# A change to a kernel

A Trainium2 kernel in raw Bass. Each change is traced through the code before it is run; then its result is given, and at the end why.

## The inputs

From the reference program:

~~~python
kernel_name = 'mk_seq_postln_d1_jaxref_r8_83b021'
~~~

The reference program's inputs, by name, type and shape:

~~~text
L0_attn_embeddings: float32 [8, 512, 128]
L0_attn_W_Q: float32 [128, 128]
L0_attn_W_K: float32 [128, 128]
L0_attn_W_V: float32 [128, 128]
L0_ffn_gate_w: float32 [128, 8]
L0_ffn_gate_b: float32 [8]
L0_ffn_w1: float32 [8, 128, 512]
L0_ffn_b1: float32 [8, 512]
L0_ffn_w2: float32 [8, 512, 128]
L0_ffn_b2: float32 [8, 128]
L0_ffn_ln_g: float32 [128]
L0_ffn_ln_b: float32 [128]
~~~

## The kernel

This version passes the check below. Parts that the changes do not touch are left out, as marked.

~~~python
from contextlib import ExitStack
import concourse.bass as bass
from concourse import mybir
F32 = mybir.dt.float32
F16 = mybir.dt.float16
BF16 = mybir.dt.bfloat16
I32 = mybir.dt.int32
U32 = mybir.dt.uint32
U8 = mybir.dt.uint8
ALU = mybir.AluOpType
ACT = mybir.ActivationFunctionType
AX = mybir.AxisListType
P = 128
GROUPS = (3, 5)
UNROLL = 8
LAG = 2
TEMPERATURE = 0.9
EPS = 1e-5
WSCALE = 64.0
MASKED = -1e30
RSQRT_MAGIC = float(0x5F3759DF)
def moe_block(nc, emb, W_Q, W_K, W_V, gate_w, gate_b, w1, b1, w2, b2, ln_g, ln_b, out):
    B, S, D = emb.shape
    E, _, F = w1.shape
    TB = S // P
    NT = B * TB
    N = NT * P
    FC = F // P
    TOPK = 2
    SCALE = float(D) ** -0.5
# ... lines 31 to 37 left out
    J = sum(group_tiles)
    PREFILL = J // B
    assert J % B == 0
    ROW = D + 2
    GATE, BACK = D, D + 1
    slots = nc.dram_tensor("slots", [J * P, ROW], F32, kind="Internal").ap()
    returned = nc.dram_tensor("returned", [TOPK * N + J * P, D], F32, kind="Internal").ap()
    ctx = ExitStack()
    with ctx:
        def sb(name, shape, dt=F32):
            return ctx.enter_context(nc.sbuf_tensor(name, shape, dt))
        def sem(name):
            return ctx.enter_context(nc.semaphore(name))
# ... lines 51 to 54 left out
        before = sb("before", [P, P], F16)
# ... lines 56 to 68 left out
        OFF = [P * i * (i + 1) // 2 for i in range(TB + 1)]
        probs = sb("probs", [P, OFF[TB]])
        probsT = sb("probsT", [P, OFF[TB]])
        negmax = sb("negmax", [P, NT])
        rowsum = sb("rowsum", [P, NT])
        rinv = sb("rinv", [P, TB])
        z = sb("z", [P, TB, D])
        stats = sb("stats", [P, TB, 6])
        moments = sb("moments", [P, TB, 2])
        rstd = sb("rstd", [P, TB])
        var, square = sb("var", [P, TB]), sb("square", [P, TB])
        xn = sb("xn", [P, TB, D])
        xnT = sb("xnT", [P, S])
        x1 = sb("x1", [P, NT, D])
        gw = sb("gw", [P, E])
        gb = sb("gb", [P, E])
        lng = sb("lng", [P, D])
        lnb = sb("lnb", [P, D])
        logits = sb("logits", [P, TB, E])
# ... lines 88 to 93 left out
        NG = max(GROUPS) * TB * TOPK
        total = sb("total", [P, NG, E])
        running = sb("running", [P, NG, E])
        place = sb("place", [P, NG, E])
# ... lines 98 to 103 left out
        HB = 4
# ... lines 105 to 107 left out
        rows = sb("rows", [P, TOPK, NT, ROW])
        W = 2 * F
        wf = sb("wf", [P, W])
        PART = 2 * W + P
        experts = sb("experts", [P, E * PART], F16)
        BW, LO = F + D, 32
        bias_f = sb("bias_f", [LO + E, BW])
        bias_t = sb("bias_t", [LO + E, BW], F16)
        bias = sb("bias", [P, BW], F16)
# ... lines 117 to 124 left out
        SETS = [(0, group_b0[1] * TB, 0), (group_b0[1] * TB, mid, 1), (mid, NT, 1)]
# ... lines 126 to 130 left out
        bank = [ctx.enter_context(nc.psum_tensor(f"bank{i}", [P, 512], F32)) for i in range(8)]
        A0, A1, S01, S2, S3, T0, T1, O = bank
# ... lines 133 to 141 left out
        ew_loaded = sem("ew_loaded")
        prefilled = sem("prefilled")
        wT_psum, wT_ready = sem("wT_psum"), sem("wT_ready")
        m_psum, m_ready = sem("m_psum"), sem("m_ready")
        xT_psum, xT_ready = sem("xT_psum"), sem("xT_ready")
        g_psum, g_ready = sem("g_psum"), sem("g_ready")
        v_psum, v_ready = sem("v_psum"), sem("v_ready")
        scores_psum, negmax_ready = sem("scores_psum"), sem("negmax_ready")
        probs_ready = sem("probs_ready")
        pT_psum, pT_act, pT_dve = sem("pT_psum"), sem("pT_act"), sem("pT_dve")
        attn_psum, attn_read = sem("attn_psum"), sem("attn_read")
        dve_step = sem("dve_step")
        xn_ready, xnT_psum, xnT_ready = sem("xn_ready"), sem("xnT_psum"), sem("xnT_ready")
        halves_ready, x1_kept = sem("halves_ready"), sem("x1_kept")
        x1b_ready = sem("x1b_ready")
        rows_copied = [sem(f"rows_copied{g}") for g in range(len(GROUPS))]
        logits_psum, logits_read = sem("logits_psum"), sem("logits_read")
        chosen_ready = sem("chosen_ready")
        route_psum, route_read = sem("route_psum"), sem("route_read")
        egap_ready = sem("egap_ready")
        dispatch_ready = sem("dispatch_ready")
        dispatched = [sem(f"dispatched{g}") for g in range(len(GROUPS))]
        ws_ready = sem("ws_ready")
# ... lines 165 to 175 left out
        moments_ready, normed = sem("moments_ready"), sem("normed")
        scaled, summed = sem("scaled"), sem("summed")
        res_ready, stored = sem("res_ready"), sem("stored")
        NCONST = 14
        UNITS = 3
        UNIT = [(0, 1), (2,), (3,)]
        block = ctx.enter_context(nc.Block())
        emb_t = emb.rearrange("b (t p) d -> b p t d", p=P)
        out_t = out.rearrange("b (t p) d -> b p t d", p=P)
        def chunks(e, low):
            return experts[:, bass.ds(e * PART, 2 * W)].rearrange("p (c k d) -> p c k d", k=2, d=P)[:, :, low, :]
        @block.sync
        def _(sp):
            def batch(x, b):
                return x[b] if isinstance(b, int) else x[bass.ds(b, 1)].rearrange("a p t d -> (a p) t d")
            def copies(b, group):
                tiles = bass.ds(b * TB, TB)
                sp.wait_ge(xn_ready, b + 1)
                sp.dma_start(x1[:, tiles, :], xn[:]).then_inc(x1_kept, 16)
                sp.wait_ge(halves_ready, b + 1)
                sp.dma_start(rows[:, 1, tiles, 0:D], rows[:, 0, tiles, 0:D]).then_inc(rows_copied[group], 16)
            def load_x_in(b):
                sp.wait_ge(xT_psum, b)
                sp.dma_start(x_in[:], batch(emb_t, b)).then_inc(x_in_loaded, 16)
            def load_x_res(b):
                sp.wait_ge(attn_read, b)
                sp.dma_start(x_res[:], batch(emb_t, b)).then_inc(x_res_loaded, 16)
            def beside_step(b, group):
                load_x_in(b + 2)
                copies(b - 1, group)
                load_x_res(b + 1)
# ... lines 207 to 228 left out
            for g in range(len(GROUPS)):
                sp.wait_ge(dispatched[g], 16 * TOPK * GROUPS[g] * TB)
                i0, i1 = group_first[g] // UNROLL, (group_first[g] + group_tiles[g]) // UNROLL
                def slot_loads(i, first=False):
                    if not first:
                        sp.wait_ge(meta_loaded, 16 * i)
# ... lines 235 to 238 left out
                    for s in range(UNROLL):
# ... lines 240 to 242 left out
                        elif s >= HB:
                            sp.wait_ge(slotT_psum, s - HB + 1)
                        sp.dma_start(slot_x[:, s % HB, :], slots[bass.ds(first_slot + s * P, P), 0:D]).then_inc(slot_loaded[s % HB], 16)
                if i0 == 0:
                    slot_loads(0, first=True)
# ... lines 248 to 264 left out
        def _(pe):
            def transpose_x(b):
                pe.wait_ge(x_in_loaded, (b + 1) * 16)
                if not isinstance(b, int) or b:
                    pe.wait_ge(v_ready, b)
                for t in range(TB):
                    m = nc.tensor.transpose(A0[:, t * P:(t + 1) * P], x_in[:, t, :], ident[:])
                m.then_inc(xT_psum, 1)
            def project_g(b):
                pe.wait_ge(xT_ready, b + 1)
                nc.tensor.matmul(A0[:], mqk[:], xT[:], start=True, stop=True).then_inc(g_psum, 1)
            def project_v(b):
                pe.wait_ge(g_ready, b + 1)
                for t in range(TB):
                    m = nc.tensor.matmul(A0[:, t * P:(t + 1) * P], xT[:, t * P:(t + 1) * P], wv[:], start=True, stop=True)
                m.then_inc(v_psum, 1)
            def scores(b):
                pe.wait_ge(g_ready, b + 1)
                if not isinstance(b, int) or b:
                    pe.wait_ge(probs_ready, b * UNITS)
                for u in range(UNITS):
                    for i in UNIT[u]:
                        nc.tensor.matmul(score[i], gT[:, i * P:(i + 1) * P], xT[:, 0:(i + 1) * P], start=True, stop=False)
                        m = nc.tensor.matmul(score[i][:, i * P:(i + 1) * P], ident_b[:], mask[:], start=False, stop=True)
                    m.then_inc(scores_psum, 1)
            def transpose_probs(b, u):
                bk = (T0, T1, T0)[u]
                pe.wait_ge(probs_ready, b * UNITS + (u + 1))
                if u == 2:
                    pe.wait_ge(pT_act, b * 2 + 1)
                elif u == 0:
                    if not isinstance(b, int) or b:
                        pe.wait_ge(pT_act, b * 2)
                elif not isinstance(b, int) or b:
                    pe.wait_ge(pT_dve, b)
                o0 = OFF[UNIT[u][0]]
                for i in UNIT[u]:
                    for j in range(i + 1):
                        o = OFF[i] + j * P
                        m = nc.tensor.transpose(bk[:, o - o0:o - o0 + P], probs[:, o:o + P], ident[:])
                m.then_inc(pT_psum, 1)
            def weigh_values(b, u):
                if u == 1:
                    pe.wait_ge(pT_dve, b + 1)
                else:
                    pe.wait_ge(pT_act, b * 2 + (1 if u == 0 else 2))
                if u == 0:
                    pe.wait_ge(v_ready, b + 1)
                    if not isinstance(b, int) or b:
                        pe.wait_ge(attn_read, b)
                for i in UNIT[u]:
                    for j in range(i + 1):
                        o = OFF[i] + j * P
                        m = nc.tensor.matmul(O[:, i * P:(i + 1) * P], probsT[:, o:o + P], v[:, j, :],
                                             start=(j == 0), stop=(j == i))
                if u == UNITS - 1:
                    m.then_inc(attn_psum, 1)
            def transpose_xn(b):
                pe.wait_ge(xn_ready, b + 1)
                if not isinstance(b, int) or b:
                    pe.wait_ge(logits_read, b)
                for t in range(TB):
                    m = nc.tensor.transpose(A1[:, t * P:(t + 1) * P], xn[:, t, :], ident[:])
                m.then_inc(xnT_psum, 1)
            def gate(b):
                pe.wait_ge(xnT_ready, b + 1)
                for t in range(TB):
                    m = nc.tensor.matmul(A1[:, t * E:(t + 1) * E], xnT[:, t * P:(t + 1) * P], gw[:], start=True, stop=True)
                m.then_inc(logits_psum, 1)
            def step(b, first=False, last=False, routed=False):
                if not last:
                    transpose_x(b + 1)
                transpose_probs(b, 0)
                if routed:
                    pe.wait_ge(route_read, 1)
                transpose_probs(b, 1)
                if not last:
                    project_g(b + 1)
                weigh_values(b, 0)
                transpose_probs(b, 2)
                weigh_values(b, 1)
                if not first:
                    transpose_xn(b - 1)
                weigh_values(b, 2)
                if not first:
                    gate(b - 1)
                if not last:
                    project_v(b + 1)
                    scores(b + 1)
            def prefix_sums(g):
                last_b = group_b0[g] + GROUPS[g]
                pe.wait_ge(chosen_ready, last_b)
                pe.wait_ge(pT_dve, min(last_b + 2, B))
                t0, n = group_b0[g] * TB, GROUPS[g] * TB
                picked = chosen[:, :, t0:t0 + n, :].rearrange("p k t e -> p k (t e)")
                w = TOPK * n * E
                halves = (T1, O)
                if g:
                    pe.wait_ge(attn_read, last_b)
                else:
                    pe.wait_ge(attn_read, last_b + 2)
                nc.tensor.matmul(halves[0][:, 0:w].rearrange("p (k c) -> p k c", k=TOPK), before[:], picked, start=True, stop=True)
                nc.tensor.matmul(halves[1][:, 0:w].rearrange("p (k c) -> p k c", k=TOPK), ones_h[:], picked, start=True, stop=True).then_inc(route_psum, 1)
            pe.wait_ge(const_ready, NCONST)
            pe.wait_ge(w_loaded, 48)
# ... lines 370 to 379 left out
            ROUTE_AT = group_b0[1] + 2
# ... lines 381 to 392 left out
            pe.wait_ge(bias_ready, 5)
            pe.wait_ge(dispatch_ready, 2)
            pe.wait_ge(logits_read, B)
            def transpose_slots(i, s):
                pe.wait_ge(slot_loaded[s % HB], i * (UNROLL // HB * 16) + (s // HB + 1) * 16)
                src = slot_x[:, s % HB, :].bitcast(F16)
                dst = psT[s % 2][:, 0:P].bitcast(F16)
                for k in range(2):
                    m = nc.tensor.transpose(dst[:, k * P:(k + 1) * P], src[:, k * D:(k + 1) * D], ident_h[:])
                m.then_inc(slotT_psum, 1)
            def of_expert(col, n, offset):
                return experts[:].bitcast(U8)[:, 2 * col:][:, bass.ds(offset, 2 * n)].bitcast(F16)
            def expand(i, s, e):
                pe.wait_ge(slotT_ready, i * UNROLL + (s + 1))
                xh, xl = slot_xT[:, s % 2, 0:P], slot_xT[:, s % 2, P:2 * P]
                picked = of_expert(2 * W, P, e)
                for c in range(FC):
                    o = psH[s % 2][:, c * P:(c + 1) * P]
                    high, low = of_expert(2 * c * P, P, e), of_expert((2 * c + 1) * P, P, e)
                    nc.tensor.matmul(o, high, xh, start=True, stop=False)
                    nc.tensor.matmul(o, high, xl, start=False, stop=False)
                    nc.tensor.matmul(o, low, xh, start=False, stop=False)
                    m = nc.tensor.matmul(o, bias[:, c * P:(c + 1) * P], picked, start=False, stop=True)
                m.then_inc(h_psum, 1)
            def contract(j, s, e):
                pe.wait_ge(h_split, j + 1)
                both, main = psY[s % HB][:, 0:2 * D], psY[s % HB][:, 0:D]
                for c in range(FC):
                    col, rows_c = 2 * (F + c * D), slice(c * P, (c + 1) * P)
                    if c == FC - 1:
                        nc.tensor.matmul(main, of_expert(2 * W, P, e), bias[:, F:BW], start=False, stop=False)
                        nc.tensor.matmul(main, hl[:, s % HB, rows_c], of_expert(col, D, e), start=False, stop=False)
                    m = nc.tensor.matmul(both, hh[:, s % HB, rows_c], of_expert(col, 2 * D, e), start=(c == 0), stop=(c == FC - 1))
                    if c < FC - 1:
                        nc.tensor.matmul(main, hl[:, s % HB, rows_c], of_expert(col, D, e), start=False, stop=False)
                m.then_inc(y_psum, 1)
            def expert_numbers(first, n):
                _, e = nc.values_load_multi_w_load_instructions(expert_of[0:1, bass.ds(first, n)],
                                                                engines=[mybir.EngineType.PE], min_val=0, max_val=E - 1,
                                                                skip_runtime_bounds_check_because="assign() computes 0 .. E - 1")
                return [pe.snap(x * (2 * PART)) for x in e]
            def body(i, last=False):
                e = expert_numbers(i * UNROLL, UNROLL + LAG)
                for s in range(UNROLL):
                    if s < UNROLL - 1:
                        transpose_slots(i, s + 1)
                    elif not last:
                        transpose_slots(i + 1, 0)
                    if not isinstance(i, int) or i or s >= LAG:
                        contract(i * UNROLL + s - LAG, (s - LAG) % UNROLL, e[s])
                    expand(i, s, e[s + LAG])
# ... lines 444 to 452 left out
        def _(act):
            def copy_g(b):
                act.wait_ge(g_psum, b + 1)
                nc.scalar.activation(gT[:], A0[:], ACT.Copy).then_inc(g_ready, 1)
            def copy_v(b):
                act.wait_ge(v_psum, b + 1)
                nc.scalar.activation(v[:].rearrange("p t d -> p (t d)"), A0[:], ACT.Copy).then_inc(v_ready, 1)
            def copy_xnT(b):
                act.wait_ge(xnT_psum, b + 1)
                nc.scalar.activation(xnT[:], A1[:], ACT.Copy).then_inc(xnT_ready, 1)
            def copy_probsT(b, u):
                act.wait_ge(pT_psum, b * UNITS + (u + 1))
                a, n = OFF[UNIT[u][0]], OFF[UNIT[u][-1] + 1] - OFF[UNIT[u][0]]
                nc.scalar.activation(probsT[:, a:a + n], T0[:, 0:n], ACT.Copy).then_inc(pT_act, 1)
            def exponentials(b):
                for u in range(UNITS):
                    act.wait_ge(negmax_ready, b * UNITS + (u + 1))
                    for i in UNIT[u]:
                        col = bass.ds(b * TB + i, 1)
                        m = nc.scalar.activation(probs[:, OFF[i]:OFF[i + 1]], score[i], ACT.Exp,
                                                 bias=negmax[:, col], accum_out=rowsum[:, col])
                    m.then_inc(probs_ready, 1)
            def copy_xT(b):
                act.wait_ge(xT_psum, b + 1)
                nc.scalar.activation(xT[:], A0[:], ACT.Copy).then_inc(xT_ready, 1)
            def load_expert(e):
                if not isinstance(e, int) or e:
                    act.wait_ge(wl_ready, e)
                act.dma_start(wf[:, 0:F], w1[bass.ds(e, 1)].rearrange("a p f -> (a p) f")).then_inc(ew_loaded, 16)
                act.dma_start(wf[:, F:W].rearrange("p (c d) -> p c d", c=FC),
                             w2[bass.ds(e, 1)].rearrange("a (c p) d -> p (a c) d", p=P)).then_inc(ew_loaded, 16)
            def prefill(b):
                act.dma_start(slots[bass.ds(b * (PREFILL * P), PREFILL * P), :].rearrange("(j p) w -> p j w", p=P),
                             y[:, bass.ds(b * PREFILL, PREFILL), :]).then_inc(prefilled, 16)
            def weights_high(e):
                act.wait_ge(ws_ready, e + 1)
                nc.scalar.activation(chunks(e, 0), wf[:].rearrange("p (c d) -> p c d", d=P), ACT.Copy).then_inc(wh_ready, 1)
            def step(b, first=False, last=False):
                if not last:
                    copy_xT(b + 1)
                copy_probsT(b, 0)
                if not last:
                    copy_g(b + 1)
                if not first:
                    load_expert(b)
                prefill(b)
                copy_probsT(b, 2)
                if not first:
                    copy_xnT(b - 1)
                if not last:
                    copy_v(b + 1)
                    exponentials(b + 1)
                weights_high(b)
            def gate_exp(g):
                t0, n = group_b0[g] * TB, GROUPS[g] * TB
                act.wait_ge(chosen_ready, group_b0[g] + GROUPS[g])
                nc.scalar.activation(egap[:, t0:t0 + n], gap[:, t0:t0 + n], ACT.Exp,
                                     scale=1.0 / TEMPERATURE).then_inc(egap_ready, 1)
            load_expert(0)
            act.wait_ge(const_ready, NCONST)
            act.wait_ge(wT_psum, 1)
            nc.scalar.activation(wqkT[:], A1[:, 0:2 * P], ACT.Copy).then_inc(wT_ready, 1)
            act.wait_ge(m_psum, 1)
            nc.scalar.activation(mqk[:], A1[:, 2 * P:3 * P], ACT.Copy, scale=SCALE).then_inc(m_ready, 1)
            copy_xT(0)
            copy_g(0)
            copy_v(0)
            exponentials(0)
            step(0, first=True)
            ROUTE_AT = group_b0[1] + 2
            with act.Fori(1, ROUTE_AT) as b:
                step(b)
            gate_exp(0)
            with act.Fori(ROUTE_AT, B - 1) as b:
                step(b)
            step(B - 1, last=True)
            copy_xnT(B - 1)
            gate_exp(1)
            def copy_slots(j, s):
                act.wait_ge(slotT_psum, j + 1)
                nc.scalar.activation(slot_xT[:, s % 2, :], psT[s % 2][:, 0:P].bitcast(F16), ACT.Copy).then_inc(slotT_ready, 1)
            def gelu(j, s):
                act.wait_ge(h_psum, j + 1)
                nc.scalar.activation(h[:, s % 2, :], psH[s % 2][:], ACT.Gelu, scale=1.0 / WSCALE).then_inc(gelu_ready, 1)
            def weigh_low(j, s):
                nc.scalar.activation(y_low[:, s % HB, :], psY[s % HB][:, D:2 * D], ACT.Copy,
                                     scale=slot_meta[:, bass.ds(j, 1), 0:1].rearrange("p a d -> p (a d)")).then_inc(y_low_ready, 1)
            def body(i, last=False):
                act.wait_ge(meta_loaded, (i + 1) * 16)
                for s in range(UNROLL):
                    if s < UNROLL - 1 or not last:
                        copy_slots(i * UNROLL + (s + 1), s + 1)
                    gelu(i * UNROLL + s, s)
                    if not isinstance(i, int) or i or s >= LAG:
                        weigh_low(i * UNROLL + (s - LAG), (s - LAG) % UNROLL)
# ... lines 548 to 552 left out
            for s in range(LAG):
                act.wait_ge(y_psum, J - LAG + s + 1)
                weigh_low(J - LAG + s, (J - LAG + s) % UNROLL)
            def normalise(i, second):
                t0, t1, g = SETS[i]
                act.wait_ge(moments_ready, len(SETS) * second + i + 1)
                for u0, u1 in ((t0, (t0 + t1) // 2), ((t0 + t1) // 2, t1)):
                    for t in range(u0, u1):
                        m = nc.scalar.activation(pair[second][:, t, :], pair[0][:, t, :], ACT.Identity,
                                                 bias=sum_shift[:, t:t + 1], scale=sum_rstd[:, t:t + 1])
                    m.then_inc(res_ready if second else normed, 1)
            for second in (0, 1):
                for i in range(len(SETS)):
                    normalise(i, second)
        @block.vector
        def _(dve):
            chain = [0]
            def link(ins):
                chain[0] += 1
                ins.then_inc(dve_step, 1)
                dve.wait_ge(dve_step, chain[0])
            def maxima(b):
                for u in range(UNITS):
                    dve.wait_ge(scores_psum, b * UNITS + (u + 1))
                    for i in UNIT[u]:
                        m = nc.vector.reduce_max(negmax[:, bass.ds(b * TB + i, 1)], score[i], AX.X, negate=True)
                    m.then_inc(negmax_ready, 1)
            def copy_probsT(b):
                dve.wait_ge(pT_psum, b * UNITS + 2)
                a, n = OFF[2], OFF[3] - OFF[2]
                nc.vector.tensor_copy(probsT[:, a:a + n], T1[:, 0:n]).then_inc(pT_dve, 1)
            def residual(b):
                dve.wait_ge(attn_psum, b + 1)
                nc.vector.reciprocal(rinv[:], rowsum[:, bass.ds(b * TB, TB)])
                dve.drain()
                dve.wait_ge(x_res_loaded, (b + 1) * 16)
                for t in range(TB):
                    m = nc.vector.scalar_tensor_tensor(out=z[:, t, :], in0=O[:, t * P:(t + 1) * P], scalar=rinv[:, t:t + 1],
                                                       in1=x_res[:, t, :], op0=ALU.mult, op1=ALU.add)
                m.then_inc(attn_read, 1)
            def rsqrt_step(i, r, variance, tmp):
                v = nc.vector
                if i == 0:
                    v.tensor_scalar(r.bitcast(I32), variance.bitcast(I32), -0.5, RSQRT_MAGIC, ALU.mult, ALU.add)
                elif i in (1, 5):
                    v.tensor_tensor(tmp, r, r, ALU.mult)
                elif i == 2:
                    v.tensor_tensor(tmp, tmp, variance, ALU.mult)
                elif i == 3:
                    v.scalar_tensor_tensor(out=tmp, in0=tmp, scalar=-10.0 / 3.0, in1=tmp, op0=ALU.add, op1=ALU.mult)
                elif i == 4:
                    v.scalar_tensor_tensor(out=r, in0=tmp, scalar=5.0, in1=r, op0=ALU.add, op1=ALU.mult)
                elif i == 6:
                    v.scalar_tensor_tensor(out=tmp, in0=tmp, scalar=-0.5 * 0.375 ** 3, in1=variance, op0=ALU.mult, op1=ALU.mult)
                else:
                    v.scalar_tensor_tensor(out=r, in0=tmp, scalar=1.5 * 0.375, in1=r, op0=ALU.add, op1=ALU.mult)
            def norm_and_choose(b, norm=True, choose=True):
                v = nc.vector
                c = b - 1
                tiles, ctiles = (bass.ds(x * TB, TB) for x in (b, c))
                if norm:
                    dve.wait_ge(attn_read, b + 1)
                    for t in range(TB):
                        v.bn_stats(stats[:, t, :], z[:, t, :])
                if choose:
                    dve.wait_ge(logits_psum, b)
                    v.tensor_tensor(logits[:], A1[:, 0:TB * E].rearrange("p (t e) -> p t e", t=TB),
                                    gb[:].rearrange("p (a e) -> p a e", a=1).broadcast_to([P, TB, E]), ALU.add).then_inc(logits_read, 1)
                dve.drain()
                if norm:
                    for t in range(TB):
                        v.bn_aggr(moments[:, t, :], stats[:, t, :])
                if choose:
                    for t in range(TB):
                        v.max(top[:, t, :], logits[:, t, :])
                dve.drain()
                if norm:
                    v.tensor_scalar(var[:].rearrange("p (t a) -> p t a", a=1), moments[:, :, 1:2], EPS, None, ALU.add)
                if choose:
                    for t in range(TB):
                        v.max_index(topi[:, t, :], top[:, t, :], logits[:, t, :])
                    v.tensor_tensor(gap[:, ctiles].rearrange("p (t a) -> p t a", a=1), top[:, :, 1:2], top[:, :, 0:1], ALU.subtract)
                dve.drain()
                if norm:
                    rsqrt_step(0, rstd[:], var[:], square[:])
                if choose:
                    for k in range(TOPK):
                        m = v.tensor_tensor(chosen[:, k, ctiles, :],
                                            expert_id[:].rearrange("p (a e) -> p a e", a=1).broadcast_to([P, TB, E]),
                                            topi[:, :, k:k + 1].broadcast_to([P, TB, E]), ALU.is_equal)
                    m.then_inc(chosen_ready, 1)
                if norm:
                    for i in range(1, 8):
                        dve.drain()
                        rsqrt_step(i, rstd[:], var[:], square[:])
                    dve.drain()
                    if not isinstance(b, int) or b:
                        dve.wait_ge(xnT_psum, b)
                        dve.wait_ge(x1_kept, b * 16)
                    for t in range(TB):
                        m = v.tensor_scalar(xn[:, t, :], z[:, t, :], moments[:, t, 0:1], rstd[:, t:t + 1],
                                            ALU.subtract, ALU.mult)
                    m.then_inc(xn_ready, 1)
                    dve.drain()
                    halves = rows[:].bitcast(F16)
                    v.tensor_copy(halves[:, 0, tiles, 0:D], xn[:])
                    dve.drain()
                    v.tensor_tensor(halves[:, 0, tiles, D:2 * D], xn[:], halves[:, 0, tiles, 0:D], ALU.subtract).then_inc(halves_ready, 1)
            def step(b, first=False, last=False):
                copy_probsT(b)
                residual(b)
                if not last:
                    maxima(b + 1)
                norm_and_choose(b, choose=not first)
            def split_biases():
                dve.wait_ge(bias_loaded, 64)
                v, low = nc.vector, slice(LO, LO + E)
                v.tensor_scalar(bias_f[low, :], bias_f[low, :], WSCALE, None, ALU.mult).then_inc(bias_ready, 1)
                v.tensor_scalar(bias[0:E, :], bias_f[0:E, :], WSCALE, None, ALU.mult).then_inc(bias_ready, 1)
                dve.wait_ge(bias_ready, 2)
                v.tensor_copy(bias_t[low, :], bias_f[low, :]).then_inc(bias_ready, 1)
                dve.wait_ge(bias_ready, 3)
                v.tensor_tensor(bias[low, :], bias_f[low, :], bias_t[low, :], ALU.subtract).then_inc(bias_ready, 2)
            def assign(g):
                t0, n = group_b0[g] * TB, GROUPS[g] * TB
                m, w = TOPK * n, TOPK * n * E
                dve.wait_ge(route_psum, g + 1)
                pre, tot = T1[:, 0:w], O[:, 0:w]
                flat = lambda x: x[:, 0:m, :].rearrange("p m e -> p (m e)")
                nc.vector.tensor_copy(flat(place), pre)
                link(nc.vector.tensor_copy(flat(total), tot))
                nc.vector.memset(rinv[0:1, 0:1], 0.0).then_inc(route_read, 1)
                for e in range(E):
                    ins = nc.vector.tensor_tensor_scan(running[:, 0:m, e], ones[:, 0:m], total[:, 0:m, e], 0.0,
                                                       ALU.mult, ALU.add)
                link(ins)
                link(nc.vector.tensor_scalar(padded_i[:], running[:, m - 1, :], float(P - 1), None, ALU.add))
                link(nc.vector.tensor_scalar(padded_i[:], padded_i[:], -P, None, ALU.bitwise_and))
                link(nc.vector.tensor_copy(padded[:], padded_i[:]))
                link(nc.vector.tensor_tensor_scan(ends[:], ones[:, 0:E], padded[:], 0.0, ALU.mult, ALU.add))
                link(nc.vector.tensor_tensor(base[:], ends[:], padded[:], ALU.subtract))
                link(nc.vector.tensor_tensor(flat(place), flat(place), flat(running), ALU.add))
                link(nc.vector.tensor_tensor(flat(place), flat(place), flat(total), ALU.subtract))
                link(nc.vector.tensor_tensor(place[:, 0:m, :], place[:, 0:m, :],
                                             base[:].rearrange("p (a e) -> p a e", a=1).broadcast_to([P, m, E]), ALU.add))
                for k in range(TOPK):
                    ins = nc.vector.tensor_tensor(place[:, k * n:(k + 1) * n, :], place[:, k * n:(k + 1) * n, :],
                                                  chosen[:, k, t0:t0 + n, :], ALU.mult)
                link(ins)
                link(nc.vector.tensor_reduce(slot_f[:, 0:m], place[:, 0:m, :], AX.X, ALU.add))
                link(nc.vector.tensor_scalar(slot_of[:, g, 0:m], slot_f[:, 0:m], float(group_first[g] * P), None, ALU.add))
                nt = group_tiles[g]
                link(nc.vector.tensor_tensor(passed[:, 0:nt, :],
                                             tile_start[:, 0:nt].rearrange("p (t a) -> p t a", a=1).broadcast_to([1, nt, E]),
                                             ends[0:1, :].rearrange("p (a e) -> p a e", a=1).broadcast_to([1, nt, E]), ALU.is_ge))
                link(nc.vector.tensor_reduce(passed_n[:, 0:nt], passed[:, 0:nt, :], AX.X, ALU.add))
                j0 = LAG + group_first[g]
                link(nc.vector.tensor_scalar(expert_of[:, j0:j0 + nt], passed_n[:, 0:nt], float(E - 1), None, ALU.min))
                dve.wait_ge(egap_ready, g + 1)
                link(nc.vector.tensor_scalar(p1[:, t0:t0 + n], egap[:, t0:t0 + n], WSCALE, WSCALE, ALU.mult, ALU.add))
                link(nc.vector.reciprocal(p1[:, t0:t0 + n], p1[:, t0:t0 + n]))
                col = lambda k: rows[:, k, t0:t0 + n, GATE]
                nc.vector.tensor_copy(col(0), p1[:, t0:t0 + n])
                link(nc.vector.tensor_tensor(col(1), p1[:, t0:t0 + n], egap[:, t0:t0 + n], ALU.mult))
                nc.vector.memset(rinv[0:1, 0:1], 0.0).then_inc(dispatch_ready, 1)
            nc.vector.memset(ones[:], 1.0).then_inc(ones_ready, 1)
            dve.wait_ge(ones_ready, 1)
            dve.wait_ge(small_loaded, 64)
            dve.wait_ge(const_ready, NCONST)
            maxima(0)
            ROUTE_AT = group_b0[1] + 2
            split_biases()
            step(0, first=True)
            with dve.Fori(1, ROUTE_AT) as b:
                step(b)
            assign(0)
            with dve.Fori(ROUTE_AT, B - 1) as b:
                step(b)
            step(B - 1, last=True)
            norm_and_choose(B, norm=False)
            assign(1)
            def split(i, s):
                dve.wait_ge(gelu_ready, i * UNROLL + (s + 1))
                nc.vector.tensor_copy(hh[:, s % HB, :], h[:, s % 2, :])
                dve.drain()
                nc.vector.tensor_tensor(hl[:, s % HB, :], h[:, s % 2, :], hh[:, s % HB, :], ALU.subtract).then_inc(h_split, 1)
            def weigh(j, s):
                tile = bass.ds(j, 1)
                flat = "p a d -> p (a d)"
                dve.wait_ge(y_low_ready, j + 1)
                nc.vector.scalar_tensor_tensor(out=y[:, tile, 0:D].rearrange(flat), in0=psY[s % HB][:, 0:D],
                                               scalar=slot_meta[:, tile, 0:1].rearrange(flat), in1=y_low[:, s % HB, :],
                                               op0=ALU.mult, op1=ALU.add).then_inc(y_ready, 1)
            def body(i):
                dve.wait_ge(meta_loaded, (i + 1) * 16)
                for s in range(UNROLL):
                    split(i, s)
                    if not isinstance(i, int) or i or s >= LAG:
                        weigh(i * UNROLL + (s - LAG), (s - LAG) % UNROLL)
# ... lines 752 to 756 left out
            def set_moments(i, second):
# ... lines 758 to 771 left out
                nc.vector.scalar_tensor_tensor(out=sum_shift[:, t0:t1].rearrange(one, a=1), in0=sum_moments[:, t0:t1, 0:1], scalar=-1.0,
                                               in1=rstd_.rearrange(one, a=1), op0=ALU.mult, op1=ALU.mult).then_inc(moments_ready, 1)
            for i, (t0, t1, g) in enumerate(SETS):
                dve.wait_ge(pair_loaded[i], 16 * TOPK)
# ... lines 776 to 782 left out
        def _(pool):
# ... lines 784 to 801 left out
            g.iota(tile_start[:], [[P, max(group_tiles)]], base=0, channel_multiplier=0,
                   allow_small_or_imprecise_dtypes=True).then_inc(const_ready, 1)
            g.iota(rows[:, :, :, BACK].bitcast(I32), [[N, TOPK], [P, NT]], base=0, channel_multiplier=1).then_inc(const_ready, 1)
            g.memset(y[:], 0.0).then_inc(made, 1)
            pool.wait_ge(made, 4)
            g.iota(y[:, :, BACK].bitcast(I32), [[P, J]], base=TOPK * N, channel_multiplier=1).then_inc(const_ready, 1)
            g.memset(expert_of[:], 0).then_inc(const_ready, 1)
            g.memset(bias[:], 0.0).then_inc(const_ready, 1)
            by_expert = experts[:].rearrange("p (e m) -> p e m", e=E)[:, :, 2 * W:PART]
            g.memset(by_expert, 0.0).then_inc(made, 1)
# ... lines 812 to 817 left out
            def split_weights(e):
                pool.wait_ge(ew_loaded, e * 32 + 32)
                g.tensor_tensor(wf[:], wf[:], wscale[:].broadcast_to([P, W]), ALU.mult).then_inc(ws_ready, 1)
                pool.wait_ge(wh_ready, e + 1)
                g.tensor_tensor(chunks(e, 1), wf[:].rearrange("p (c d) -> p c d", d=P), chunks(e, 0), ALU.subtract).then_inc(wl_ready, 1)
            def dispatch(gr, t0, t1):
                n = GROUPS[gr] * TB
                for t in range(t0, t1):
                    for k in range(TOPK):
                        c = k * n + t
                        g.indirect_dma_start(slots, bass.IndirectOffsetOnAxis(ap=slot_of[:, gr, c:c + 1], axis=0),
                                             rows[:, k, group_b0[gr] * TB + t, :], None).then_inc(dispatched[gr], 16)
            split_first = group_b0[1] + 2
            with pool.Fori(0, split_first) as e:
                split_weights(e)
            parts = E - split_first
            for i in range(parts):
                split_weights(split_first + i)
                if i == 0:
                    pool.wait_ge(dispatch_ready, 1)
                    pool.wait_ge(prefilled, 16 * -(-group_tiles[0] // PREFILL))
                    pool.wait_ge(rows_copied[0], 16 * GROUPS[0])
                n = GROUPS[0] * TB
                dispatch(0, n * i // parts, n * (i + 1) // parts)
            pool.wait_ge(dispatch_ready, 2)
            pool.wait_ge(prefilled, 16 * B)
            pool.wait_ge(rows_copied[1], 16 * GROUPS[1])
            dispatch(1, 0, GROUPS[1] * TB)
            pool.wait_ge(x1_kept, 16 * B)
            for b in range(B):
                tiles = slice(b * TB, (b + 1) * TB)
# ... lines 849 to 857 left out
            for t0, t1, _ in SETS:
                half = (t0 + t1) // 2
                for u0, u1 in ((t0, half), (half, t1)):
# ... lines 861 to 863 left out
                    g.tensor_tensor(z_, z_, lng[:].rearrange("p (a d) -> p a d", a=1).broadcast_to([P, u1 - u0, D]),
                                    ALU.mult).then_inc(scaled, 1)
                    pool.wait_ge(scaled, n)
                    g.tensor_tensor(z_, z_, x1[:, u0:u1, :], ALU.add).then_inc(summed, 1)
_INS = ["L0_attn_embeddings", "L0_attn_W_Q", "L0_attn_W_K", "L0_attn_W_V", "L0_ffn_gate_w", "L0_ffn_gate_b",
        "L0_ffn_w1", "L0_ffn_b1", "L0_ffn_w2", "L0_ffn_b2", "L0_ffn_ln_g", "L0_ffn_ln_b"]
def kernel(**inputs):
# ... lines 871 to 876 left out
    for name in _INS:
        a = _np.ascontiguousarray(inputs[name])
        arrays[f"in_{name}_dram"] = a
        args.append(nc.dram_tensor(f"in_{name}_dram", a.shape, _mybir.dt.from_np(a.dtype), kind="ExternalInput").ap())
    shape = arrays["in_L0_attn_embeddings_dram"].shape
    args.append(nc.dram_tensor("out_0_dram", shape, _mybir.dt.float32, kind="ExternalOutput").ap())
# ... lines 883 to 886 left out
~~~

## The check

Each version is built for the chip and then run in the instruction-level simulator with its race detector on. The run must end, and the outputs must be finite and agree with the reference within bounds. A version can fail by a data race, a semaphore race, a deadlock, NaN or inf, wrong values, a read of memory that it has not written, or a refusal by the build. The simulator fills memory that was never written with NaN and refuses most reads of bytes that still belong to an earlier tile.

## Change 1, to the kernel above

~~~diff
--- before.py
+++ after.py
@@ -75,7 +75,7 @@
         z = sb("z", [P, TB, D])
         stats = sb("stats", [P, TB, 6])
         moments = sb("moments", [P, TB, 2])
-        rstd = sb("rstd", [P, TB])
+        rstd, shift = sb("rstd", [P, TB]), sb("shift", [P, TB])
         var, square = sb("var", [P, TB]), sb("square", [P, TB])
         xn = sb("xn", [P, TB, D])
         xnT = sb("xnT", [P, S])
@@ -148,10 +148,11 @@
         v_psum, v_ready = sem("v_psum"), sem("v_ready")
         scores_psum, negmax_ready = sem("scores_psum"), sem("negmax_ready")
         probs_ready = sem("probs_ready")
-        pT_psum, pT_act, pT_dve = sem("pT_psum"), sem("pT_act"), sem("pT_dve")
+        pT_psum, pT_ready = sem("pT_psum"), sem("pT_ready")
         attn_psum, attn_read = sem("attn_psum"), sem("attn_read")
         dve_step = sem("dve_step")
         xn_ready, xnT_psum, xnT_ready = sem("xn_ready"), sem("xnT_psum"), sem("xnT_ready")
+        rstd_ready, high_ready = sem("rstd_ready"), sem("high_ready")
         halves_ready, x1_kept = sem("halves_ready"), sem("x1_kept")
         x1b_ready = sem("x1b_ready")
         rows_copied = [sem(f"rows_copied{g}") for g in range(len(GROUPS))]
@@ -182,6 +183,8 @@
         block = ctx.enter_context(nc.Block())
         emb_t = emb.rearrange("b (t p) d -> b p t d", p=P)
         out_t = out.rearrange("b (t p) d -> b p t d", p=P)
+        def halves_of(b):
+            return rows[:].bitcast(F16)[:, 0, bass.ds(b * TB, TB), :]
         def chunks(e, low):
             return experts[:, bass.ds(e * PART, 2 * W)].rearrange("p (c k d) -> p c k d", k=2, d=P)[:, :, low, :]
         @block.sync
@@ -291,12 +294,9 @@
                 bk = (T0, T1, T0)[u]
                 pe.wait_ge(probs_ready, b * UNITS + (u + 1))
                 if u == 2:
-                    pe.wait_ge(pT_act, b * 2 + 1)
-                elif u == 0:
-                    if not isinstance(b, int) or b:
-                        pe.wait_ge(pT_act, b * 2)
-                elif not isinstance(b, int) or b:
-                    pe.wait_ge(pT_dve, b)
+                    pe.wait_ge(pT_ready, b * UNITS + 1)
+                elif u == 0 and (not isinstance(b, int) or b):
+                    pe.wait_ge(pT_ready, b * UNITS)
                 o0 = OFF[UNIT[u][0]]
                 for i in UNIT[u]:
                     for j in range(i + 1):
@@ -304,10 +304,7 @@
                         m = nc.tensor.transpose(bk[:, o - o0:o - o0 + P], probs[:, o:o + P], ident[:])
                 m.then_inc(pT_psum, 1)
             def weigh_values(b, u):
-                if u == 1:
-                    pe.wait_ge(pT_dve, b + 1)
-                else:
-                    pe.wait_ge(pT_act, b * 2 + (1 if u == 0 else 2))
+                pe.wait_ge(pT_ready, b * UNITS + (u + 1))
                 if u == 0:
                     pe.wait_ge(v_ready, b + 1)
                     if not isinstance(b, int) or b:
@@ -343,18 +340,18 @@
                 weigh_values(b, 0)
                 transpose_probs(b, 2)
                 weigh_values(b, 1)
+                weigh_values(b, 2)
                 if not first:
                     transpose_xn(b - 1)
-                weigh_values(b, 2)
-                if not first:
-                    gate(b - 1)
                 if not last:
                     project_v(b + 1)
                     scores(b + 1)
+                if not first:
+                    gate(b - 1)
             def prefix_sums(g):
                 last_b = group_b0[g] + GROUPS[g]
                 pe.wait_ge(chosen_ready, last_b)
-                pe.wait_ge(pT_dve, min(last_b + 2, B))
+                pe.wait_ge(pT_ready, UNITS * min(last_b + 2, B))
                 t0, n = group_b0[g] * TB, GROUPS[g] * TB
                 picked = chosen[:, :, t0:t0 + n, :].rearrange("p k t e -> p k (t e)")
                 w = TOPK * n * E
@@ -463,7 +460,17 @@
             def copy_probsT(b, u):
                 act.wait_ge(pT_psum, b * UNITS + (u + 1))
                 a, n = OFF[UNIT[u][0]], OFF[UNIT[u][-1] + 1] - OFF[UNIT[u][0]]
-                nc.scalar.activation(probsT[:, a:a + n], T0[:, 0:n], ACT.Copy).then_inc(pT_act, 1)
+                nc.scalar.activation(probsT[:, a:a + n], (T0, T1, T0)[u][:, 0:n], ACT.Copy).then_inc(pT_ready, 1)
+            def normalise_x(b, first=False):
+                act.wait_ge(rstd_ready, b + 1)
+                if not first:
+                    act.wait_ge(x1_kept, b * 16)
+                    act.wait_ge(halves_ready, b)
+                for t in range(TB):
+                    m = nc.scalar.activation(xn[:, t, :], z[:, t, :], ACT.Identity, bias=shift[:, t:t + 1], scale=rstd[:, t:t + 1])
+                m.then_inc(xn_ready, 1)
+                act.wait_ge(xn_ready, b + 1)
+                nc.scalar.activation(halves_of(b)[:, :, 0:D], xn[:], ACT.Copy).then_inc(high_ready, 1)
             def exponentials(b):
                 for u in range(UNITS):
                     act.wait_ge(negmax_ready, b * UNITS + (u + 1))
@@ -491,6 +498,7 @@
                 if not last:
                     copy_xT(b + 1)
                 copy_probsT(b, 0)
+                copy_probsT(b, 1)
                 if not last:
                     copy_g(b + 1)
                 if not first:
@@ -498,6 +506,7 @@
                 prefill(b)
                 copy_probsT(b, 2)
                 if not first:
+                    normalise_x(b - 1, first=isinstance(b, int) and b == 1)
                     copy_xnT(b - 1)
                 if not last:
                     copy_v(b + 1)
@@ -520,12 +529,14 @@
             exponentials(0)
             step(0, first=True)
             ROUTE_AT = group_b0[1] + 2
-            with act.Fori(1, ROUTE_AT) as b:
+            step(1)
+            with act.Fori(2, ROUTE_AT) as b:
                 step(b)
             gate_exp(0)
             with act.Fori(ROUTE_AT, B - 1) as b:
                 step(b)
             step(B - 1, last=True)
+            normalise_x(B - 1)
             copy_xnT(B - 1)
             gate_exp(1)
             def copy_slots(j, s):
@@ -577,15 +588,13 @@
                     for i in UNIT[u]:
                         m = nc.vector.reduce_max(negmax[:, bass.ds(b * TB + i, 1)], score[i], AX.X, negate=True)
                     m.then_inc(negmax_ready, 1)
-            def copy_probsT(b):
-                dve.wait_ge(pT_psum, b * UNITS + 2)
-                a, n = OFF[2], OFF[3] - OFF[2]
-                nc.vector.tensor_copy(probsT[:, a:a + n], T1[:, 0:n]).then_inc(pT_dve, 1)
             def residual(b):
                 dve.wait_ge(attn_psum, b + 1)
                 nc.vector.reciprocal(rinv[:], rowsum[:, bass.ds(b * TB, TB)])
                 dve.drain()
                 dve.wait_ge(x_res_loaded, (b + 1) * 16)
+                if not isinstance(b, int) or b:
+                    dve.wait_ge(xn_ready, b)
                 for t in range(TB):
                     m = nc.vector.scalar_tensor_tensor(out=z[:, t, :], in0=O[:, t * P:(t + 1) * P], scalar=rinv[:, t:t + 1],
                                                        in1=x_res[:, t, :], op0=ALU.mult, op1=ALU.add)
@@ -609,7 +618,7 @@
             def norm_and_choose(b, norm=True, choose=True):
                 v = nc.vector
                 c = b - 1
-                tiles, ctiles = (bass.ds(x * TB, TB) for x in (b, c))
+                ctiles = bass.ds(c * TB, TB)
                 if norm:
                     dve.wait_ge(attn_read, b + 1)
                     for t in range(TB):
@@ -646,23 +655,18 @@
                         dve.drain()
                         rsqrt_step(i, rstd[:], var[:], square[:])
                     dve.drain()
-                    if not isinstance(b, int) or b:
-                        dve.wait_ge(xnT_psum, b)
-                        dve.wait_ge(x1_kept, b * 16)
-                    for t in range(TB):
-                        m = v.tensor_scalar(xn[:, t, :], z[:, t, :], moments[:, t, 0:1], rstd[:, t:t + 1],
-                                            ALU.subtract, ALU.mult)
-                    m.then_inc(xn_ready, 1)
-                    dve.drain()
-                    halves = rows[:].bitcast(F16)
-                    v.tensor_copy(halves[:, 0, tiles, 0:D], xn[:])
-                    dve.drain()
-                    v.tensor_tensor(halves[:, 0, tiles, D:2 * D], xn[:], halves[:, 0, tiles, 0:D], ALU.subtract).then_inc(halves_ready, 1)
+                    v.scalar_tensor_tensor(out=shift[:].rearrange("p (t a) -> p t a", a=1), in0=moments[:, :, 0:1], scalar=-1.0,
+                                           in1=rstd[:].rearrange("p (t a) -> p t a", a=1), op0=ALU.mult, op1=ALU.mult).then_inc(rstd_ready, 1)
+            def low_halves(b):
+                dve.wait_ge(high_ready, b + 1)
+                x_high, x_low = halves_of(b)[:, :, 0:D], halves_of(b)[:, :, D:2 * D]
+                nc.vector.tensor_tensor(x_low, xn[:], x_high, ALU.subtract).then_inc(halves_ready, 1)
             def step(b, first=False, last=False):
-                copy_probsT(b)
                 residual(b)
                 if not last:
                     maxima(b + 1)
+                if not first:
+                    low_halves(b - 1)
                 norm_and_choose(b, choose=not first)
             def split_biases():
                 dve.wait_ge(bias_loaded, 64)
@@ -729,6 +733,7 @@
             with dve.Fori(ROUTE_AT, B - 1) as b:
                 step(b)
             step(B - 1, last=True)
+            low_halves(B - 1)
             norm_and_choose(B, norm=False)
             assign(1)
             def split(i, s):
~~~

### Trace

1. Hunks in order.
 - New SBUF `shift` [P,TB], F32.
 - `pT_act` and `pT_dve` merge into `pT_ready`. New semaphores `rstd_ready`, `high_ready`.
 - New helper `halves_of(b)`, an F16 view of `rows`, k=0, tiles of b.
 - PE: `transpose_probs` and `weigh_values` wait on `pT_ready`. `weigh_values(b, 2)` moves before `transpose_xn(b - 1)`, and `gate(b - 1)` after `scores(b + 1)`. `prefix_sums` waits `UNITS * min(last_b + 2, B)`.
 - ACT: copies all three units (T0, T1, T0); new `normalise_x` writes `xn` and the high halves; step 1 is peeled; `normalise_x(B - 1)` in the tail.
 - DVE: loses `copy_probsT` and the `xn` writes; gains a wait on `xn_ready` in `residual`, the `shift` instruction, and `low_halves`.

2. `pT_ready` counts. ACT issues u=0, 1, 2 per batch, so after batch b the value is 3(b+1). ACT is strict FIFO by the Trainium skill's PSUM page, and each increment is attached to its activation.
 - b=0: unit 0 writes T0 with no wait, unit 1 writes T1, unit 2 waits for 1, the T0 copy.
 - b=4: unit 0 waits for 12, unit 2 for 13, and `weigh_values` for 13, 14, 15.
 - b=7: 21 and 22, then 22, 23, 24.
 Does unit 1 lose its guard on T1 now that `pT_dve >= b` is gone? Unit 0 already waited `pT_ready, b * UNITS` on the same PE queue, and that value includes the T1 copy of b-1. Guarded.

3. `prefix_sums(0)`: last_b=3, waits for 15 and for attn_read 5, while T1 was last copied in batch 4 (value 14). For g=1 the wait is 24, the final total. T1 and O are both free. In a routed step, `pe.wait_ge(route_read, 1)` still precedes the next T1 write, and ACT reads T1 only after `pT_psum` for that write.

4. `probsT` region of unit 1, now written by ACT: could it overwrite what PE still reads for b-1? ACT waits `pT_psum, b * UNITS + (u + 1)`, raised by a transpose that PE issues after all `weigh_values(b-1)`. The TensorE page states that matmuls complete in program order. Safe.

5. Can `xn` be overwritten while read? Readers of batch b-1 are PE `transpose_xn`, the SP copy to `x1`, the ACT high copy and DVE `low_halves`. Before writing, `normalise_x(b)` waits `x1_kept, b * 16` and `halves_ready, b`. The former `xnT_psum` wait is not there. ACT step b, however, ran `copy_xnT(b - 1)`, which waits `act.wait_ge(xnT_psum, b + 1)` at argument b-1, thus value b; `normalise_x(b)` comes in step b+1. So the PE read is over. With b=1: values 16, 1, and xnT_psum 1. With b=7: 112, 7, 7.
 Could the x1 count be filled by a later DMA's partial increments? The next copy is issued only after xn_ready b+1, which comes after this wait. No.

6. RAW on ACT: the high copy reads `xn` just written. `act.wait_ge(xn_ready, b + 1)` stands between, on a completion increment of the last activation. Ordered.

7. `z`, `rstd`, `shift`. ACT waits `rstd_ready, b + 1`, attached to the `shift` instruction, which follows `dve.drain()` after `rsqrt_step(7)`. `z` was finished by `attn_read`. WAR: `residual(b+1)` waits `xn_ready` at b+1 before writing `z`, and the later `rsqrt_step(0)` and `shift` writes stand behind the same wait on DVE. `xn_ready` rides the last of the TB activations, so all their operand reads are over. `moments` is read by `shift` and next written by DVE `bn_aggr`, after later drains.

8. Values. shift = -mean·rstd, and ACT computes rstd·z + shift, which equals (z-mean)·rstd. Shapes are [P,TB,1] on all three operands. The ACT bias and scale are [P,1] SBUF columns, the form in the printed `normalise`. The F16 outputs go to SBUF, so no PSUM width rule enters. `halves_of(b)[:, :, D:2 * D]` occupies F32 columns 64..127 of ROW=130, clear of GATE 128 and BACK 129.

9. `rows` ordering. ACT writes high, `high_ready`; DVE waits b+1, writes low, `halves_ready`; SP waits `halves_ready, b + 1` before copying, then `rows_copied`; Pool waits that before `dispatch`. The chain covers ACT's bytes. `assign(0)` writes the GATE column of tiles 0..11, while ACT may be in batch 4 or later, tiles 16 and up. `assign(1)` follows `low_halves(B - 1)`.

10. Deadlock, step b=1. PE: `transpose_x(2)`, probs units, `project_g(2)`, values, raises attn_psum 2, then waits xn_ready 1. ACT: after `copy_probsT(1, 2)` it waits rstd_ready 1, from DVE step 0. DVE step 0 has no choose part; `maxima(1)` used scores(1) of PE step 0. ACT raises xn_ready 1; PE transposes, ACT copies `xnT`. DVE `residual(1)` needs attn_psum 2 and xn_ready 1, both met. `maxima(2)` needs `scores(2)`, which is behind `project_v(2)` only. `low_halves(0)` needs high_ready 1. `norm_and_choose(1)` needs `gate(0)`, whose xnT_ready 1 is met. No cycle.

11. Middle, b=5: ACT needs rstd_ready 5, x1_kept 64, halves_ready 4, all from step 4 or from copies(3). SP question: `copies(b-1)` now waits halves_ready b, which lies behind `residual(b)` and thus behind x_res_loaded 16(b+1). `load_x_res(b)` is issued in `beside_step(b-1)`, an iteration earlier, so the loads run ahead. The SP prologue and tail are left out; nothing printed there contradicts this order.

12. Tail: PE `gate(6)` ends step 7; DVE `norm_and_choose(7)` raises rstd_ready 8; ACT `normalise_x(7)` waits for that, 112 and halves_ready 7 (`low_halves(6)` in DVE step 7). Then high_ready 8, `low_halves(7)`, and logits 8 feed `norm_and_choose(B, norm=False)`. PE's closing calls are left out, but the printed waits can be met.

13. Moved `gate`: A1 is written after `xnT_ready`, read by DVE, and `transpose_xn` waits logits_read at its own argument. `scores(b+1)` does not use `xnT` and keeps its `probs_ready` wait. `xnT` is overwritten only after a later PE transpose. Bank A1 is never shared at once. Of the weights path, ACT `weights_high` and Pool `split_weights` keep their order. Pool's wait at dispatch needs `gate_exp(0)`, which ACT issues after step 4, and rows_copied 48, from batches 0 to 2; neither depends on Pool's later splits.

14. Peeled `step(1)`: `normalise_x(0, first=True)` skips the two waits, rightly, since nothing used `xn` before. `load_expert(1)` waits wl_ready 1, as the loop did. `shift` adds 4·TB bytes, and the semaphores grow by one.

15. Weighing: no fault was found. The riskiest new access is ACT overwriting `xn` with no explicit wait on PE; it is closed by the `xnT_psum` wait inside `copy_xnT` of the preceding batch. Next is the longer dependence of SP on `halves_ready`, closed by the order in `beside_step`, with its unseen ends as the remaining risk. The forecast is a pass.

Verdict before the run: it passes the check (chance of passing: 87 in 100).

### Result

The version failed with a data race.

~~~text
RaceCondition: Single-core race (core 0)
WRITE(rinv) without proper synchronization with prior op WRITE(rinv) which is DVE instruction #227, but this WRITE is only synchronized with DVE instructions through #226.
Prior Instruction I-3243 : DVE Memset wait:S[dve_step]>=19 out=[dt.float32@rinv_set:[[4, 1], [1, 1]]] mode=Const constant=0  update:S[dispatch_ready]++1
Current Instruction I-3252 : DVE Reciprocal out=[dt.float32@rinv_set:[[4, 128], [1, 4]]] in=[dt.float32@rowsum_set:R[DVE_tmp_3257][[32, 128], [1, 4]]] 
~~~

## Trying a fix

The message sets two DVE writes of `rinv` against each other. The prior one, #227, is the one-element memset at the end of `assign(0)` that raises `dispatch_ready`; the current one is the reciprocal in `residual` of the first step after it, ordered only through #226. The last `link` waits for `dve_step` 19, which precedes the memset, and nothing later on DVE waits for the memset. Before the change, DVE's `copy_probsT` stood between them: its completion raised `pT_dve`, PE's `weigh_values` waited for that, and `attn_psum` carried the order back. The deletion of `copy_probsT(b)` from DVE's `step` cut that path; `attn_psum` now rests on ACT's `pT_ready`. The repair can wait for the memset's own completion. After the memset is the right place, because the reciprocal also runs in the loop. The `route_read` memset is followed by links.

~~~diff
--- before.py
+++ after.py
@@ -720,4 +720,5 @@
                 link(nc.vector.tensor_tensor(col(1), p1[:, t0:t0 + n], egap[:, t0:t0 + n], ALU.mult))
                 nc.vector.memset(rinv[0:1, 0:1], 0.0).then_inc(dispatch_ready, 1)
+                dve.wait_ge(dispatch_ready, g + 1)
             nc.vector.memset(ones[:], 1.0).then_inc(ones_ready, 1)
             dve.wait_ge(ones_ready, 1)
~~~

Each `assign(g)` raises `dispatch_ready` once, so the new wait asks for 1 and then 2, each already issued by DVE itself: no cycle arises. DVE passes it only after the memset has completed, so the next reciprocal is ordered behind that write. The second increment comes after the first wait, so the count cannot be disturbed. The remaining risk is another order that the removed DVE copy had supplied; the drains and the waits on `xn_ready` and `high_ready` appear to cover the printed ones. Chance of passing: 88 in 100.

The patched version passed the check.

The run confirms that the race on `rinv` is gone and that no second fault shows; the patched version was not run on a chip. The wait is a cure: it orders exactly the two writes that the message names. "nothing later on DVE waits for the memset" is too wide: `dve.drain()` in `residual` does, but after the reciprocal. In `assign(1)` no printed `rinv` write follows; a `dve.drain()` between `assign(0)` and the second loop would also serve.

## Why change 1 failed

The rule that decides the case is the message's: a second write of the same bytes on DVE must be ordered behind the first one's completion, by a wait for it or for a later DVE compute instruction, or by a drain. Before the change a round trip through PE supplied it. The Trainium skill's VectorE page reports stale reads on the same engine after a write with no semaphore between. Whether a late zero could land in `rinv[0, 0]` on a chip is not shown by these runs.

The trace in hindsight. No step visited the boundary between `assign(0)` and `step(5)` on DVE. Step 2 treated the loss of `pT_dve` only as a guard on bank T1, and step 4 looked at the moved copy only for `probsT`. Both closed correctly, but what else the completion of the removed copy had ordered went unchecked.

Step 7 checked `z`, `rstd`, `shift` and `moments` and left out `rinv`, although `residual` is in the changed code. Searching for `rinv` finds three writers: the reciprocal and the two memsets in `assign`. Asking of each what the next writer waits for leaves one of them open. Step 15's "no fault was found" rested on that gap. The counts 15 and 24 for `prefix_sums` recount correctly.

To carry over. When a change moves an instruction to another engine, follow its increment back to the engine it left, and check every earlier access there, dummy memsets at phase boundaries included, that relied on that round trip before the same bytes are used again, wherever at least one of the two accesses is a write.
